# A change to a kernel

A Trainium2 kernel in raw Bass. Each change is traced through the code before it is run; then its result is given, and at the end why.

## The inputs

From the reference program:

~~~python
kernel_name = 'mk_adj_preln_d1_adj_r2_3c8eb3'
_drawn_inputs = setup_inputs
def setup_inputs(seed: int=0):
    np.random.seed(seed)
    _w = jnp.asarray
    def _rec_inputs():
        import jax
        import jax.numpy as jnp
        _gk = jax.random.key(seed)
        x = 7.22e-05 + 1 * jax.random.normal(jax.random.fold_in(_gk, 1), (32, 256, 256), jnp.float32)
        _a = jax.random.bernoulli(jax.random.fold_in(_gk, 2), 0.015625, (256, 256))
        _a = jnp.logical_or(_a, jnp.swapaxes(_a, -1, -2))
        _a = jnp.logical_or(_a, jnp.eye(256, dtype=bool))
        _af = _a.astype(jnp.float32)
        _af = _af * jax.random.uniform(jax.random.fold_in(_gk, 3), (256, 256), jnp.float32, 0.05, 0.00390622)
        adj = _af
        return (x, adj)
    x, adj = _rec_inputs()
    def _L0_gnn_setup():
        import jax, jax.numpy as jnp
        import numpy as np
        B, N, D, T = (64, 128, 256, 3)
        def _lin(v, W, b):
            return jnp.einsum('...i,oi->...o', v, W) + b
        key = jax.random.key(seed)
        ks = jax.random.split(key, 12)
        s2 = 1.0 / np.sqrt(2 * D)
        s1 = 1.0 / np.sqrt(D)
        return {'x': jax.random.normal(ks[0], (B, N, D), jnp.float32), 'in_mat': jax.random.uniform(ks[1], (N, N), jnp.float32) / N, 'out_mat': jax.random.uniform(ks[2], (N, N), jnp.float32) / N, 'w3_w': jax.random.normal(ks[3], (D, 2 * D), jnp.float32) * s2, 'w3_b': jnp.zeros((D,), jnp.float32), 'u3_w': jax.random.normal(ks[4], (D, D), jnp.float32) * s1, 'u3_b': jnp.zeros((D,), jnp.float32), 'w4_w': jax.random.normal(ks[5], (D, 2 * D), jnp.float32) * s2, 'w4_b': jnp.zeros((D,), jnp.float32), 'w5_w': jax.random.normal(ks[6], (D, 2 * D), jnp.float32) * s2, 'w5_b': jnp.zeros((D,), jnp.float32), 'u5_w': jax.random.normal(ks[7], (D, D), jnp.float32) * s1, 'u5_b': jnp.zeros((D,), jnp.float32)}
    _L0_gnn_all = _L0_gnn_setup()
    _L0_gnn_in = {k: v for k, v in _L0_gnn_all.items() if k in ('w3_w', 'w3_b', 'u3_w', 'u3_b', 'w4_w', 'w4_b', 'w5_w', 'w5_b', 'u5_w', 'u5_b')}
    del _L0_gnn_all
    return {'x': x, 'adj': adj, 'L0_gnn_w3_w': _L0_gnn_in['w3_w'], 'L0_gnn_w3_b': _L0_gnn_in['w3_b'], 'L0_gnn_u3_w': _L0_gnn_in['u3_w'], 'L0_gnn_u3_b': _L0_gnn_in['u3_b'], 'L0_gnn_w4_w': _L0_gnn_in['w4_w'], 'L0_gnn_w4_b': _L0_gnn_in['w4_b'], 'L0_gnn_w5_w': _L0_gnn_in['w5_w'], 'L0_gnn_w5_b': _L0_gnn_in['w5_b'], 'L0_gnn_u5_w': _L0_gnn_in['u5_w'], 'L0_gnn_u5_b': _L0_gnn_in['u5_b']}
def setup_inputs(seed=0):
    import zlib
    import numpy as np
    out = dict(_drawn_inputs(seed))
    spreads = {'L0_gnn_w3_b': (0.0, 0.586),
     'L0_gnn_u3_b': (0.0, 0.511),
     'L0_gnn_w4_b': (0.0, 0.8),
     'L0_gnn_w5_b': (0.0, 0.1),
     'L0_gnn_u5_b': (0.0, 0.1)}
    factors = {'L0_gnn_w4_w': 6.146}
    for name, (base, spread) in spreads.items():
        noise = np.random.default_rng([zlib.crc32(name.encode()), seed]).standard_normal(out[name].shape)
        drawn = base * np.exp(spread * noise) if base else spread * noise
        out[name] = jnp.asarray(drawn.astype(out[name].dtype))
    for name, factor in factors.items():
        out[name] = (out[name] * factor).astype(out[name].dtype)
    return out
~~~

## The kernel

This version passes the check below.

~~~python
from contextlib import ExitStack
import concourse.bass as bass
from concourse import mybir
F32 = mybir.dt.float32
F32R = mybir.dt.float32r
ALU = mybir.AluOpType
ACT = mybir.ActivationFunctionType
P = 128
EPS = 1e-5
ADJ, U3, W4, W5, W34, U5 = range(6)
def gnn_kernel(nc, x, adj, w3_w, w3_b, u3_w, u3_b, w4_w, w4_b, w5_w, w5_b, u5_w, u5_b, out):
    NBATCH, N, D = x.shape
    STEPS = 3
    GB = 512 // N
    ROWS = GB * N
    KC = D // P
    NCH = N // P
    RB = GB * NCH
    GROUPS = NBATCH // GB
    PAIRS = GROUPS // 2
    SEGS = 2 * STEPS
    LAST = PAIRS * SEGS - 1
    BK = 32
    BP = P // BK
    assert D == 256 and N == 256 and GROUPS % 2 == 0
    x_rows = x.rearrange("(g b) (p c) d -> g p b (c d)", b=GB, c=NCH)
    out_rows = out.rearrange("(g b) (p c) d -> g p b (c d)", b=GB, c=NCH)
    with ExitStack() as ctx:
        def sb(name, shape, dt=F32):
            return ctx.enter_context(nc.sbuf_tensor(name, shape, dt))
        def psum(name, shape):
            return ctx.enter_context(nc.psum_tensor(name, shape, F32))
        def sem(name):
            return ctx.enter_context(nc.semaphore(name))
        ident = sb("ident", [P, P])
        neg_half = sb("neg_half", [P, RB])
        warm = sb("warm", [P, 1])
        w_nat = {k: sb(f"{k}_nat", [P, KC, 2 * D]) for k in ("w3", "w4", "w5")}
        u_nat = {k: sb(f"{k}_nat", [P, KC, D]) for k in ("u3", "u5")}
        adj_nat = sb("adj_nat", [P, NCH, N])
        w_sum = {k: sb(f"{k}_sum", [P, KC, D]) for k in ("w3", "w4", "w5")}
        w_diff = sb("w_diff", [P, KC, D])
        mat_hi = sb("mat_hi", [P, 6, KC, D], F32R)
        mat_lo = sb("mat_lo", [P, 6, KC, D], F32R)
        bias_rows = sb("bias_rows", [5 * KC, P])
        bias_cols = sb("bias_cols", [P, 5 * KC])
        bias_z = sb("bias_z", [P, KC])
        bias_r = sb("bias_r", [P, KC])
        bias_h = sb("bias_h", [P, KC])
        x_in = [sb(f"x_in{q}", [P, RB, D]) for q in range(2)]
        x_keep = [sb(f"x_keep{q}", [P, RB, D]) for q in range(2)]
        normed = [sb(f"normed{q}", [P, RB, D]) for q in range(2)]
        nat_hi = [sb(f"nat_hi{q}", [P, RB, D], F32R) for q in range(2)]
        nat_lo = [sb(f"nat_lo{q}", [P, RB, D], F32R) for q in range(2)]
        hT = [sb(f"hT{q}", [P, KC, ROWS]) for q in range(2)]
        hT_hi = [sb(f"hT_hi{q}", [P, KC, ROWS], F32R) for q in range(2)]
        hT_lo = [sb(f"hT_lo{q}", [P, KC, ROWS], F32R) for q in range(2)]
        y_out = [sb(f"y_out{q}", [P, RB, D]) for q in range(2)]
        a_hi = sb("a_hi", [P, KC, ROWS], F32R)
        a_lo = sb("a_lo", [P, KC, ROWS], F32R)
        r = sb("r", [P, KC, ROWS])
        rh = sb("rh", [P, KC, ROWS])
        rh_hi = sb("rh_hi", [P, KC, ROWS], F32R)
        rh_lo = sb("rh_lo", [P, KC, ROWS], F32R)
        z = sb("z", [P, KC, ROWS])
        hv = sb("hv", [P, KC, ROWS])
        delta = sb("delta", [P, KC, ROWS])
        blocks = sb("blocks", [P, BP, KC, RB, BK])
        moved = sb("moved", [P, BP, KC, RB, BK])
        bounce = nc.dram_tensor("bounce", [P, BP, KC * RB * BK], F32, kind="Internal").ap()
        stats = sb("stats", [P, RB, 6])
        mean2 = sb("mean2", [P, RB])
        mdiff = sb("mdiff", [P, RB])
        msq = sb("msq", [P, RB])
        m2sum = sb("m2sum", [P, RB])
        mean = sb("mean", [P, RB])
        var = sb("var", [P, RB])
        rstd = sb("rstd", [P, RB])
        ps_a = psum("ps_a", [P, KC, ROWS])
        ps_r = psum("ps_r", [P, KC, ROWS])
        ps_h = psum("ps_h", [P, KC, ROWS])
        ps_t = psum("ps_t", [P, 2, ROWS])
        loaded = {k: sem(f"{k}_loaded") for k in ("adj", "u3", "w4", "w5", "w3", "u5")}
        b_loaded = sem("b_loaded")
        x_loaded = [sem("x_loaded_a"), sem("x_loaded_b")]
        y_free = [sem("y_free_a"), sem("y_free_b")]
        ident_zero = sem("ident_zero")
        ident_ready = sem("ident_ready")
        w_summed = sem("w_summed")
        mat_turned = sem("mat_turned")
        mat_hi_ready = sem("mat_hi_ready")
        mat_ready = sem("mat_ready")
        bias_turned = sem("bias_turned")
        bias_copied = sem("bias_copied")
        bias_ready = sem("bias_ready")
        tables_in = sem("tables_in")
        agg_done = sem("agg_done")
        r_pre_done = sem("r_pre_done")
        z_pre_done = sem("z_pre_done")
        hv_pre_done = sem("hv_pre_done")
        a_hi_ready = sem("a_hi_ready")
        a_split = sem("a_split")
        r_ready = sem("r_ready")
        z_ready = sem("z_ready")
        hv_ready = sem("hv_ready")
        rh_ready = sem("rh_ready")
        rh_hi_ready = sem("rh_hi_ready")
        rh_split = sem("rh_split")
        delta_ready = sem("delta_ready")
        zdelta_ready = sem("zdelta_ready")
        hT_new = sem("hT_new")
        hT_hi_ready = sem("hT_hi_ready")
        hT_split = sem("hT_split")
        nat_hi_ready = sem("nat_hi_ready")
        nat_split = sem("nat_split")
        blocks_ready = sem("blocks_ready")
        bounced = sem("bounced")
        moved_in = sem("moved_in")
        turned = sem("turned")
        turn_taken = sem("turn_taken")
        stat_step = sem("stat_step")
        rstd_ready = sem("rstd_ready")
        normed_ready = sem("normed_ready")
        y_ready = sem("y_ready")
        x_kept = [sem("x_kept_a"), sem("x_kept_b")]
        def seg(pair, j):
            return pair * SEGS + j
        def new_group(pair, j):
            return 2 * pair + (1 if j == 0 else 2)
        STAT_STEPS = 6
        def triple(pe, dst, st_hi, st_lo, mv_hi, mv_lo, first, last):
            pe.matmul(dst, st_hi, mv_hi, start=first, stop=False, skip_group_check=True)
            pe.matmul(dst, st_hi, mv_lo, start=False, stop=False, skip_group_check=True)
            return pe.matmul(dst, st_lo, mv_hi, start=False, stop=last, skip_group_check=True)
        def product(pe, dst, mat, o, mv_hi, mv_lo, k, first, last):
            cols = slice(o * P, (o + 1) * P)
            return triple(pe, dst[:, o, :], mat_hi[:, mat, k, cols], mat_lo[:, mat, k, cols],
                          mv_hi[:, k, :], mv_lo[:, k, :], first, last)
        def mat_bank(i):
            return (ps_r, ps_h, ps_t)[i // 2][:, i % 2, :].rearrange("p (k o) -> p k o", k=KC)
        def moved_chunk(k):
            return moved[:, :, k].rearrange("p q b f -> p b q f")
        def chunk(t, k):
            return t[:, :, k * P:(k + 1) * P].rearrange("p b (q f) -> p b q f", f=BK)
        def bits(t):
            return t.bitcast(F32)
        block = ctx.enter_context(nc.Block())
        @block.sync
        def _(sp):
            def batches(t):
                return t[:].rearrange("p (b c) d -> p b (c d)", b=GB)
            for q in range(2):
                sp.sem_inc(y_free[q], 16)
            sp.dma_start(batches(x_in[0]), x_rows[0]).then_inc(x_loaded[0], 16)
            sp.dma_start(adj_nat[:], adj.rearrange("(p c) m -> p c m", c=NCH)).then_inc(loaded["adj"], 16)
            for k, w, t in (("u3", u3_w, u_nat["u3"]), ("w4", w4_w, w_nat["w4"]), ("w5", w5_w, w_nat["w5"]),
                            ("w3", w3_w, w_nat["w3"]), ("u5", u5_w, u_nat["u5"])):
                sp.dma_start(t[:], w.rearrange("(c p) d -> p c d", p=P)).then_inc(loaded[k], 16)
            sp.dma_start(batches(x_in[1]), x_rows[1]).then_inc(x_loaded[1], 16)
            def load_next(pair, q):
                sp.wait_ge(x_kept[q], pair + 1)
                sp.dma_start(batches(x_in[q]), x_rows[2 * (pair + 1) + q]).then_inc(x_loaded[q], 16)
            def store(pair, q):
                sp.wait_ge(y_ready, 2 * pair + q + 1)
                sp.dma_start(out_rows[2 * pair + q], batches(y_out[q])).then_inc(y_free[q], 16)
            def move_blocks(s):
                for k in range(KC):
                    sp.wait_ge(blocks_ready, 2 * s + k + 1)
                    sp.dma_start(bounce[:, :, k * RB * BK:(k + 1) * RB * BK],
                                 blocks[:, :, k].rearrange("p w b f -> p w (b f)")).then_inc(bounced, 16)
                sp.wait_ge(bounced, 16 * KC * (s + 1))
                for w in range(BP):
                    sp.dma_start(moved[w * BK:(w + 1) * BK].rearrange("i q k b f -> i q (k b f)"),
                                 bounce.rearrange("(q i) w e -> w i q e", i=BK)[w]).then_inc(moved_in, 16)
            def segment(pair, j, more=True):
                s, q = seg(pair, j), j % 2
                move_blocks(s - 1)
                if j in (2, 3) and more:
                    load_next(pair, q)
                if j == SEGS - 1:
                    store(pair, 0)
                if j == 0:
                    store(pair - 1, 1)
            with sp.Fori(0, PAIRS - 1) as pair:
                for j in range(1, SEGS):
                    segment(pair, j)
                segment(pair + 1, 0)
            for j in range(1, SEGS):
                segment(PAIRS - 1, j, more=False)
            for b in range(GB):
                sp.wait_ge(y_ready, GROUPS + b)
                sp.dma_start(out_rows[GROUPS - 1][:, b], batches(y_out[1])[:, b]).then_inc(y_free[1], 16)
            sp.wait_ge(y_free[0], 16 * (PAIRS + 1))
            sp.wait_ge(y_free[1], 16 * (PAIRS + GB))
        @block.gpsimd
        def _(pool):
            nc.gpsimd.memset(ident[:], 0.0).then_inc(ident_zero, 1)
            pool.wait_ge(ident_zero, 1)
            nc.gpsimd.affine_select(out=ident[:], in_=ident[:], compare_op=ALU.not_equal, fill=1.0, base=0,
                                    pattern=[[-1, P]], channel_multiplier=1).then_inc(ident_ready, 1)
            nc.gpsimd.memset(neg_half[:], -0.5).then_inc(ident_ready, 1)
            pool.wait_ge(ident_ready, 2)
            with pool.Fori(0, GROUPS) as group:
                pool.wait_ge(stat_step, group * STAT_STEPS + STAT_STEPS)
                nc.gpsimd.tensor_tensor(rstd[:], var[:], neg_half[:], ALU.pow).then_inc(rstd_ready, 1)
        @block.tensor
        def _(pe):
            def turn_matrix(i, rows):
                for k in range(KC):
                    for o in range(KC):
                        t = pe.transpose(mat_bank(i)[:, k, o * P:(o + 1) * P], rows(o, k), ident[:])
                t.then_inc(mat_turned, 1)
            def turn_new(group, q):
                pe.wait_ge(normed_ready, group + 1)
                for k in range(KC):
                    for b in range(RB):
                        t = pe.transpose(ps_t[:, k, b * P:(b + 1) * P], normed[q][:, b, k * P:(k + 1) * P], ident[:])
                    t.then_inc(turned, 1)
            def turn_last():
                pe.wait_ge(turn_taken, 2 * GROUPS)
                pe.wait_ge(hT_new, 2 * LAST + 2)
                for b in range(RB):
                    for k in range(KC):
                        at = (b % 2) * D + k * P
                        t = pe.transpose(ps_t[:, b // 2, at:at + P], hT[1][:, k, b * P:(b + 1) * P], ident[:])
                    if b % 2 == 1:
                        t.then_inc(turned, 1)
            def segment(pair, j, tail=True, new=False):
                s, q = seg(pair, j), j % 2
                start = not tail
                if tail:
                    pe.wait_ge(a_split, 2 * s)
                else:
                    pe.wait_ge(mat_ready, ADJ + 1)
                    pe.wait_ge(bias_copied, 1)
                for c in range(KC):
                    pe.wait_ge(nat_split, 2 * s + c + 1)
                    cols = slice(c * P, (c + 1) * P)
                    for b in range(GB):
                        for m in range(NCH):
                            mm = triple(pe, ps_a[:, c, b * N:(b + 1) * N],
                                        nat_hi[q][:, b * NCH + m, cols], nat_lo[q][:, b * NCH + m, cols],
                                        mat_hi[:, ADJ, m, :], mat_lo[:, ADJ, m, :], m == 0, m == NCH - 1)
                    mm.then_inc(agg_done, 1)
                if start:
                    pe.wait_ge(w_summed, 2)
                    turn_matrix(W5, lambda o, k: w_sum["w5"][:, o, k * P:(k + 1) * P])
                    pe.wait_ge(mat_ready, U3 + 1)
                pe.wait_ge(hT_split, 2 * s + 2)
                if tail:
                    pe.wait_ge(z_ready, 2 * s)
                for o in range(KC):
                    for k in range(KC):
                        product(pe, ps_r, U3, o, hT_hi[q], hT_lo[q], k, k == 0, False)
                if start:
                    pe.wait_ge(mat_ready, W4 + 1)
                for o in range(KC):
                    for k in range(KC):
                        if o == 0:
                            pe.wait_ge(a_split, 2 * s + k + 1)
                        mm = product(pe, ps_r, W4, o, a_hi, a_lo, k, False, k == KC - 1)
                    mm.then_inc(r_pre_done, 1)
                if tail:
                    pe.wait_ge(hv_ready, 2 * s)
                else:
                    pe.wait_ge(turn_taken, 2)
                    pe.wait_ge(w_summed, 4)
                    turn_matrix(W34, lambda o, k: w_diff[:, o, k * P:(k + 1) * P])
                    pe.wait_ge(loaded["u5"], 16)
                    turn_matrix(U5, lambda o, k: u_nat["u5"][:, o, k * P:(k + 1) * P])
                    pe.wait_ge(mat_ready, W5 + 1)
                for o in range(KC):
                    for k in range(KC):
                        product(pe, ps_h, W5, o, a_hi, a_lo, k, k == 0, False)
                if start:
                    pe.wait_ge(mat_ready, W34 + 1)
                for o in range(KC):
                    pe.wait_ge(r_ready, 2 * s + o + 1)
                    for k in range(KC):
                        mm = product(pe, ps_r, W34, o, a_hi, a_lo, k, False, k == KC - 1)
                    mm.then_inc(z_pre_done, 1)
                if start:
                    pe.wait_ge(mat_ready, U5 + 1)
                if new:
                    group = new_group(pair, j)
                    pe.wait_ge(turn_taken, 2 * group)
                    turn_new(group, 1 - q)
                for o in range(KC):
                    for k in range(KC):
                        if o == 0:
                            pe.wait_ge(rh_split, 2 * s + k + 1)
                        mm = product(pe, ps_h, U5, o, rh_hi, rh_lo, k, False, k == KC - 1)
                    mm.then_inc(hv_pre_done, 1)
            pe.wait_ge(ident_ready, 1)
            pe.wait_ge(b_loaded, 5 * 16)
            pe.transpose(ps_a[:, 0, 0:5 * KC], bias_rows[:], ident[0:5 * KC, 0:5 * KC]).then_inc(bias_turned, 1)
            pe.wait_ge(loaded["adj"], 16)
            turn_matrix(ADJ, lambda o, k: adj_nat[:, o, k:N:NCH])
            pe.wait_ge(loaded["u3"], 16)
            turn_matrix(U3, lambda o, k: u_nat["u3"][:, o, k * P:(k + 1) * P])
            turn_new(0, 0)
            pe.wait_ge(w_summed, 1)
            turn_matrix(W4, lambda o, k: w_sum["w4"][:, o, k * P:(k + 1) * P])
            segment(0, 0, tail=False, new=True)
            with pe.Fori(0, PAIRS - 1) as pair:
                for j in range(1, SEGS):
                    segment(pair, j, new=j == SEGS - 1)
                segment(pair + 1, 0, new=True)
            for j in range(1, SEGS):
                segment(PAIRS - 1, j)
            turn_last()
        @block.scalar
        def _(act):
            def split_new(group, q):
                act.wait_ge(normed_ready, group + 1)
                nc.scalar.activation(nat_hi[q][:], normed[q][:], ACT.Relu).then_inc(nat_hi_ready, 2)
            def take_new(q, group):
                for k in range(KC):
                    act.wait_ge(turned, 2 * group + k + 1)
                    nc.scalar.activation(hT_hi[q][:, k, :], ps_t[:, k, :], ACT.Relu).then_inc(hT_hi_ready, 1)
                    nc.scalar.activation(hT[q][:, k, :], ps_t[:, k, :], ACT.Relu).then_inc(turn_taken, 1)
            def split_matrix(i):
                act.wait_ge(mat_turned, i + 1)
                nc.scalar.activation(mat_hi[:, i], mat_bank(i), ACT.Copy).then_inc(mat_hi_ready, 1)
            def keep_x(pair, q, s):
                act.wait_ge(zdelta_ready, 2 * (s - 1))
                act.wait_ge(normed_ready, 2 * pair + q + 1)
                act.wait_ge(x_loaded[q], 16 * (pair + 1))
                nc.scalar.activation(x_keep[q][:], x_in[q][:], ACT.Copy).then_inc(x_kept[q], 1)
            def segment(pair, j, tail=True, new=False, more=True):
                s, q = seg(pair, j), j % 2
                last_step = j in (0, SEGS - 1)
                if j in (2, 3):
                    keep_x(pair, q, s)
                for c in range(KC):
                    act.wait_ge(agg_done, 2 * s + c + 1)
                    nc.scalar.activation(a_hi[:, c, :], ps_a[:, c, :], ACT.Copy).then_inc(a_hi_ready, 1)
                if not tail:
                    split_matrix(W5)
                if tail and not last_step:
                    act.wait_ge(hT_new, 2 * s)
                    nc.scalar.activation(hT_hi[1 - q][:], hT[1 - q][:], ACT.Copy).then_inc(hT_hi_ready, 2)
                if tail:
                    act.wait_ge(rh_ready, 2 * s)
                for o in range(KC):
                    act.wait_ge(r_pre_done, 2 * s + o + 1)
                    nc.scalar.activation(r[:, o, :], ps_r[:, o, :], ACT.Sigmoid,
                                         bias=bias_r[:, o:o + 1]).then_inc(r_ready, 1)
                if not tail:
                    split_matrix(W34)
                    split_matrix(U5)
                for c in range(KC):
                    act.wait_ge(rh_ready, 2 * s + c + 1)
                    nc.scalar.activation(rh_hi[:, c, :], rh[:, c, :], ACT.Copy).then_inc(rh_hi_ready, 1)
                if tail and not last_step:
                    act.wait_ge(moved_in, 16 * BP * s)
                    for k in range(KC):
                        nc.scalar.activation(chunk(nat_hi[1 - q], k), moved_chunk(k),
                                             ACT.Copy).then_inc(nat_hi_ready, 1)
                if not tail:
                    split_new(1, 1)
                if j >= SEGS - 2 and more:
                    split_new(2 * (pair + 1) + q, q)
                if tail:
                    act.wait_ge(zdelta_ready, 2 * s)
                for o in range(KC):
                    act.wait_ge(z_pre_done, 2 * s + o + 1)
                    nc.scalar.activation(z[:, o, :], ps_r[:, o, :], ACT.Sigmoid,
                                         bias=bias_z[:, o:o + 1]).then_inc(z_ready, 1)
                if new:
                    if tail:
                        act.wait_ge(blocks_ready, 2 * s)
                    take_new(1 - q, new_group(pair, j))
                for o in range(KC):
                    act.wait_ge(hv_pre_done, 2 * s + o + 1)
                    nc.scalar.activation(hv[:, o, :], ps_h[:, o, :], ACT.Tanh,
                                         bias=bias_h[:, o:o + 1]).then_inc(hv_ready, 1)
            for i, b in enumerate((w3_b, u3_b, w4_b, w5_b, u5_b)):
                act.dma_start(bias_rows[i * KC:(i + 1) * KC, :], b.rearrange("(c p) -> c p", p=P)).then_inc(b_loaded, 16)
            act.wait_ge(ident_ready, 2)
            nc.scalar.activation(warm[:], neg_half[:, 0:1], ACT.Sigmoid).then_inc(tables_in, 1)
            split_matrix(ADJ)
            split_matrix(U3)
            split_new(0, 0)
            take_new(0, 0)
            split_matrix(W4)
            act.wait_ge(bias_ready, 3)
            segment(0, 0, tail=False, new=True)
            with act.Fori(0, PAIRS - 1) as pair:
                for j in range(1, SEGS):
                    segment(pair, j, new=j == SEGS - 1)
                segment(pair + 1, 0, new=True)
            for j in range(1, SEGS):
                segment(PAIRS - 1, j, more=False)
        @block.vector
        def _(dve):
            def measure(group, pair, q):
                step = lambda n: group * STAT_STEPS + n
                dve.wait_ge(x_loaded[q], 16 * (pair + 1))
                for b in range(RB):
                    last = nc.vector.bn_stats(stats[:, b, :], x_in[q][:, b, :])
                last.then_inc(stat_step, 1)
                dve.wait_ge(stat_step, step(1))
                nc.vector.tensor_tensor(mean2[:], stats[:, :, 1], stats[:, :, 4], ALU.add)
                nc.vector.tensor_tensor(mdiff[:], stats[:, :, 1], stats[:, :, 4], ALU.subtract)
                nc.vector.tensor_tensor(m2sum[:], stats[:, :, 2], stats[:, :, 5], ALU.add).then_inc(stat_step, 1)
                dve.wait_ge(stat_step, step(2))
                nc.vector.tensor_tensor(msq[:], mdiff[:], mdiff[:], ALU.mult).then_inc(stat_step, 1)
                nc.vector.tensor_scalar(mean[:], mean2[:], 0.5, None, ALU.mult).then_inc(stat_step, 1)
                dve.wait_ge(stat_step, step(4))
                nc.vector.tensor_scalar(msq[:], msq[:], 0.25, EPS, ALU.mult, ALU.add).then_inc(stat_step, 1)
                dve.wait_ge(stat_step, step(5))
                nc.vector.scalar_tensor_tensor(out=var[:], in0=m2sum[:], scalar=1.0 / D, in1=msq[:],
                                               op0=ALU.mult, op1=ALU.add).then_inc(stat_step, 1)
            def normalise(group, q):
                dve.wait_ge(rstd_ready, group + 1)
                for b in range(RB):
                    last = nc.vector.tensor_scalar(normed[q][:, b, :], x_in[q][:, b, :], mean[:, b:b + 1],
                                                   rstd[:, b:b + 1], ALU.subtract, ALU.mult)
                last.then_inc(normed_ready, 1)
            def split_new(group, q, s):
                dve.wait_ge(normed_ready, group + 1)
                dve.wait_ge(nat_hi_ready, 2 * s + 2)
                nc.vector.scalar_tensor_tensor(out=nat_lo[q][:], in0=normed[q][:], scalar=0.0, in1=bits(nat_hi[q][:]),
                                               op0=ALU.max, op1=ALU.subtract).then_inc(nat_split, 2)
            def split_matrix(i):
                dve.wait_ge(mat_hi_ready, i + 1)
                nc.vector.tensor_tensor(mat_lo[:, i], mat_bank(i), bits(mat_hi[:, i]),
                                        ALU.subtract).then_inc(mat_ready, 1)
            def take_new(q, s, group):
                for k in range(KC):
                    dve.wait_ge(hT_hi_ready, 2 * s + k + 1)
                    dve.wait_ge(turn_taken, 2 * group + k + 1)
                    nc.vector.tensor_tensor(hT_lo[q][:, k, :], hT[q][:, k, :], bits(hT_hi[q][:, k, :]),
                                            ALU.subtract).then_inc(hT_split, 1)
            def make_delta(s, q, c):
                dve.wait_ge(hv_ready, 2 * s + c + 1)
                nc.vector.tensor_tensor(delta[:, c, :], hv[:, c, :], hT[q][:, c, :],
                                        ALU.subtract).then_inc(delta_ready, 1)
            def make_zdelta(s, c):
                dve.wait_ge(delta_ready, 2 * s + c + 1)
                nc.vector.tensor_tensor(delta[:, c, :], z[:, c, :], delta[:, c, :],
                                        ALU.mult).then_inc(zdelta_ready, 1)
            def make_state(s, q, c):
                dve.wait_ge(zdelta_ready, 2 * s + c + 1)
                nc.vector.tensor_tensor(hT[q][:, c, :], hT[q][:, c, :], delta[:, c, :],
                                        ALU.add).then_inc(hT_new, 1)
            def split_a(s, c):
                dve.wait_ge(a_hi_ready, 2 * s + c + 1)
                nc.vector.tensor_tensor(a_lo[:, c, :], ps_a[:, c, :], bits(a_hi[:, c, :]),
                                        ALU.subtract).then_inc(a_split, 1)
            def split_state(s, q):
                dve.wait_ge(hT_hi_ready, 2 * s + 2)
                nc.vector.tensor_tensor(hT_lo[q][:], hT[q][:], bits(hT_hi[q][:]), ALU.subtract).then_inc(hT_split, 2)
            def make_blocks(s, q, k):
                dve.wait_ge(hT_new, 2 * s + k + 1)
                nc.vector.transpose(blocks[:, :, k].rearrange("p w b f -> p b w f"),
                                    hT[q][:, k, :].rearrange("p (b w i) -> p b w i", b=RB,
                                                             i=BK)).then_inc(blocks_ready, 1)
            def take_state(s, q):
                dve.wait_ge(moved_in, 16 * BP * (s - 1))
                for k in range(KC):
                    dve.wait_ge(nat_hi_ready, 2 * s + k + 1)
                    nc.vector.tensor_tensor(chunk(nat_lo[q], k), moved_chunk(k), chunk(bits(nat_hi[q][:]), k),
                                            ALU.subtract).then_inc(nat_split, 1)
            def add_x(pair, q, s):
                dve.wait_ge(y_free[q], 16 * (pair + 1))
                dve.wait_ge(moved_in, 16 * BP * (s + 1))
                for k in range(KC):
                    last = nc.vector.tensor_tensor(chunk(y_out[q], k), moved_chunk(k), chunk(x_keep[q], k), ALU.add)
                last.then_inc(y_ready, 1)
            def add_x_last():
                dve.wait_ge(y_free[1], 16 * PAIRS)
                for b in range(GB):
                    dve.wait_ge(turned, 2 * GROUPS + b + 1)
                    nc.vector.tensor_tensor(y_out[1][:, NCH * b:NCH * (b + 1), :],
                                            ps_t[:, b, :].rearrange("p (c d) -> p c d", d=D),
                                            x_keep[1][:, NCH * b:NCH * (b + 1), :], ALU.add).then_inc(y_ready, 1)
            def segment(pair, j, tail=True, new=False, more=True):
                s, q = seg(pair, j), j % 2
                last_step = j in (0, SEGS - 1)
                if tail:
                    make_delta(s - 1, 1 - q, 0)
                    make_zdelta(s - 1, 0)
                    make_state(s - 1, 1 - q, 0)
                    split_a(s, 0)
                    make_delta(s - 1, 1 - q, 1)
                    make_blocks(s - 1, 1 - q, 0)
                    split_a(s, 1)
                    make_zdelta(s - 1, 1)
                    make_state(s - 1, 1 - q, 1)
                    make_blocks(s - 1, 1 - q, 1)
                else:
                    for c in range(KC):
                        split_a(s, c)
                    split_matrix(W5)
                    measure(1, 0, 1)
                    normalise(1, 1)
                if tail and not last_step:
                    split_state(s + 1, 1 - q)
                for c in range(KC):
                    dve.wait_ge(r_ready, 2 * s + c + 1)
                    nc.vector.tensor_tensor(rh[:, c, :], r[:, c, :], hT[q][:, c, :], ALU.mult).then_inc(rh_ready, 1)
                if not tail:
                    split_matrix(W34)
                    split_matrix(U5)
                for c in range(KC):
                    dve.wait_ge(rh_hi_ready, 2 * s + c + 1)
                    nc.vector.tensor_tensor(rh_lo[:, c, :], rh[:, c, :], bits(rh_hi[:, c, :]),
                                            ALU.subtract).then_inc(rh_split, 1)
                if not tail:
                    split_new(1, 1, 1)
                if j in (3, 4) and more:
                    measure(2 * (pair + 1) + 1 - q, pair + 1, 1 - q)
                    normalise(2 * (pair + 1) + 1 - q, 1 - q)
                if tail and not last_step:
                    take_state(s + 1, 1 - q)
                elif tail:
                    add_x(pair if j else pair - 1, 1 - q, s - 1)
                if j >= SEGS - 2 and more:
                    split_new(2 * (pair + 1) + q, q, seg(pair + 1, q))
                if new:
                    take_new(1 - q, s + 1, new_group(pair, j))
            def sum_halves(k):
                dve.wait_ge(loaded[k], 16)
                nc.vector.tensor_tensor(w_sum[k][:], w_nat[k][:, :, 0:D], w_nat[k][:, :, D:2 * D],
                                        ALU.add).then_inc(w_summed, 1)
            measure(0, 0, 0)
            dve.wait_ge(bias_turned, 1)
            nc.vector.tensor_copy(bias_cols[:], ps_a[:, 0, 0:5 * KC]).then_inc(bias_copied, 1)
            dve.wait_ge(bias_copied, 1)
            b_w3, b_u3, b_w4, b_w5, b_u5 = (bias_cols[:, i * KC:(i + 1) * KC] for i in range(5))
            nc.vector.tensor_tensor(bias_z[:], b_w3, b_u3, ALU.add).then_inc(bias_ready, 1)
            nc.vector.tensor_tensor(bias_r[:], b_w4, b_u3, ALU.add).then_inc(bias_ready, 1)
            nc.vector.tensor_tensor(bias_h[:], b_w5, b_u5, ALU.add).then_inc(bias_ready, 1)
            normalise(0, 0)
            split_matrix(ADJ)
            split_matrix(U3)
            sum_halves("w4")
            split_new(0, 0, 0)
            sum_halves("w5")
            take_new(0, 0, 0)
            sum_halves("w3")
            split_matrix(W4)
            dve.wait_ge(w_summed, 3)
            nc.vector.tensor_tensor(w_diff[:], w_sum["w3"][:], w_sum["w4"][:], ALU.subtract).then_inc(w_summed, 1)
            segment(0, 0, tail=False, new=True)
            with dve.Fori(0, PAIRS - 1) as pair:
                for j in range(1, SEGS):
                    segment(pair, j, new=j == SEGS - 1)
                segment(pair + 1, 0, new=True)
            for j in range(1, SEGS):
                segment(PAIRS - 1, j, more=False)
            for c in range(KC):
                make_delta(LAST, 1, c)
                make_zdelta(LAST, c)
                make_state(LAST, 1, c)
            add_x_last()
_INS = ["x", "adj", "L0_gnn_w3_w", "L0_gnn_w3_b", "L0_gnn_u3_w", "L0_gnn_u3_b", "L0_gnn_w4_w", "L0_gnn_w4_b",
        "L0_gnn_w5_w", "L0_gnn_w5_b", "L0_gnn_u5_w", "L0_gnn_u5_b"]
def kernel(**inputs):
    import numpy as _np
    import concourse.bacc as _bacc
    from concourse import mybir as _mybir
    from concourse.bass_utils import run_bass_kernel_spmd as _run
    nc = _bacc.Bacc("TRN2", target_bir_lowering=False, num_devices=1)
    arrays, args = {}, []
    for name in _INS:
        a = _np.ascontiguousarray(inputs[name])
        arrays[f"in_{name}"] = a
        args.append(nc.dram_tensor(f"in_{name}", a.shape, _mybir.dt.from_np(a.dtype), kind="ExternalInput").ap())
    x = inputs["x"]
    args.append(nc.dram_tensor("out_x", x.shape, _mybir.dt.from_np(_np.dtype("float32")), kind="ExternalOutput").ap())
    gnn_kernel(nc, *args)
    r = _run(nc, [arrays], core_ids=[0])
    return r.results[0]["out_x"]
~~~

## The check

Each version is built for the chip and then run in the instruction-level simulator with its race detector on. The run must end, and the outputs must be finite and agree with the reference within bounds. A version can fail by a data race, a semaphore race, a deadlock, NaN or inf, wrong values, a read of memory that it has not written, or a refusal by the build. The simulator fills memory that was never written with NaN and refuses most reads of bytes that still belong to an earlier tile. The race detector takes semaphore waits and drains, with what follows from them, as order. Queue order serves between TensorE's matmuls and transposes, except in the row-tile case below; on another engine it does not order a compute instruction's write after an earlier compute instruction's read, whatever the distance. It also counts as data races, when nothing orders them, two engines on one PSUM bank and 32-partition quadrant, reads included; two matmuls from different row tiles of one tiling mode into one bank and quadrant; and two Pool instructions in which different Q7 cores both read or both write the same 16 partitions, the cores being counted from each operand's start partition. A wait on an engine's compute instruction covers its earlier compute instructions. Most reads of SBUF or PSUM bytes last written under another tensor's name are refused, padding included.

## Change 1, to the kernel above

~~~diff
--- before.py
+++ after.py
@@ -111,9 +111,9 @@
         hT_new = sem("hT_new")
         hT_hi_ready = sem("hT_hi_ready")
         hT_split = sem("hT_split")
+        blocks_ready = sem("blocks_ready")
         nat_hi_ready = sem("nat_hi_ready")
         nat_split = sem("nat_split")
-        blocks_ready = sem("blocks_ready")
         bounced = sem("bounced")
         moved_in = sem("moved_in")
         turned = sem("turned")
@@ -121,10 +121,14 @@
         stat_step = sem("stat_step")
         rstd_ready = sem("rstd_ready")
         normed_ready = sem("normed_ready")
+        new_nat_hi_ready = sem("new_nat_hi_ready")
+        new_nat_split = sem("new_nat_split")
         y_ready = sem("y_ready")
         x_kept = [sem("x_kept_a"), sem("x_kept_b")]
         def seg(pair, j):
             return pair * SEGS + j
+        def moved_before(pair, j):
+            return pair * (SEGS - 2) + j - 2
         def new_group(pair, j):
             return 2 * pair + (1 if j == 0 else 2)
         STAT_STEPS = 6
@@ -225,16 +229,18 @@
                         t = pe.transpose(ps_t[:, b // 2, at:at + P], hT[1][:, k, b * P:(b + 1) * P], ident[:])
                     if b % 2 == 1:
                         t.then_inc(turned, 1)
-            def segment(pair, j, tail=True, new=False):
+            def aggregate(pair, j, start):
                 s, q = seg(pair, j), j % 2
-                start = not tail
-                if tail:
-                    pe.wait_ge(a_split, 2 * s)
-                else:
+                if start:
                     pe.wait_ge(mat_ready, ADJ + 1)
                     pe.wait_ge(bias_copied, 1)
+                else:
+                    pe.wait_ge(a_split, 2 * s)
+                if j < 2:
+                    pe.wait_ge(new_nat_split, 2 * pair + q + 1)
                 for c in range(KC):
-                    pe.wait_ge(nat_split, 2 * s + c + 1)
+                    if j >= 2:
+                        pe.wait_ge(nat_split, 2 * moved_before(pair, j) + c + 1)
                     cols = slice(c * P, (c + 1) * P)
                     for b in range(GB):
                         for m in range(NCH):
@@ -242,24 +248,30 @@
                                         nat_hi[q][:, b * NCH + m, cols], nat_lo[q][:, b * NCH + m, cols],
                                         mat_hi[:, ADJ, m, :], mat_lo[:, ADJ, m, :], m == 0, m == NCH - 1)
                     mm.then_inc(agg_done, 1)
+            def segment(pair, j, tail=True, new=False):
+                s, q = seg(pair, j), j % 2
+                start = not tail
                 if start:
+                    aggregate(pair, j, start)
                     pe.wait_ge(w_summed, 2)
                     turn_matrix(W5, lambda o, k: w_sum["w5"][:, o, k * P:(k + 1) * P])
                     pe.wait_ge(mat_ready, U3 + 1)
                 pe.wait_ge(hT_split, 2 * s + 2)
-                if tail:
-                    pe.wait_ge(z_ready, 2 * s)
-                for o in range(KC):
+                for o in range(KC):
+                    if tail:
+                        pe.wait_ge(z_ready, 2 * (s - 1) + o + 1)
                     for k in range(KC):
+                        if tail and (o, k) == (1,1):
+                            aggregate(pair, j, start)
                         product(pe, ps_r, U3, o, hT_hi[q], hT_lo[q], k, k == 0, False)
                 if start:
                     pe.wait_ge(mat_ready, W4 + 1)
-                for o in range(KC):
-                    for k in range(KC):
-                        if o == 0:
-                            pe.wait_ge(a_split, 2 * s + k + 1)
+                for k in range(KC):
+                    pe.wait_ge(a_split, 2 * s + k + 1)
+                    for o in range(KC):
                         mm = product(pe, ps_r, W4, o, a_hi, a_lo, k, False, k == KC - 1)
-                    mm.then_inc(r_pre_done, 1)
+                        if k == KC - 1:
+                            mm.then_inc(r_pre_done, 1)
                 if tail:
                     pe.wait_ge(hv_ready, 2 * s)
                 else:
@@ -313,7 +325,7 @@
         def _(act):
             def split_new(group, q):
                 act.wait_ge(normed_ready, group + 1)
-                nc.scalar.activation(nat_hi[q][:], normed[q][:], ACT.Relu).then_inc(nat_hi_ready, 2)
+                nc.scalar.activation(nat_hi[q][:], normed[q][:], ACT.Relu).then_inc(new_nat_hi_ready, 1)
             def take_new(q, group):
                 for k in range(KC):
                     act.wait_ge(turned, 2 * group + k + 1)
@@ -352,6 +364,8 @@
                 for c in range(KC):
                     act.wait_ge(rh_ready, 2 * s + c + 1)
                     nc.scalar.activation(rh_hi[:, c, :], rh[:, c, :], ACT.Copy).then_inc(rh_hi_ready, 1)
+                if j >= SEGS - 2 and more:
+                    split_new(2 * (pair + 1) + q, q)
                 if tail and not last_step:
                     act.wait_ge(moved_in, 16 * BP * s)
                     for k in range(KC):
@@ -359,8 +373,6 @@
                                              ACT.Copy).then_inc(nat_hi_ready, 1)
                 if not tail:
                     split_new(1, 1)
-                if j >= SEGS - 2 and more:
-                    split_new(2 * (pair + 1) + q, q)
                 if tail:
                     act.wait_ge(zdelta_ready, 2 * s)
                 for o in range(KC):
@@ -418,11 +430,11 @@
                     last = nc.vector.tensor_scalar(normed[q][:, b, :], x_in[q][:, b, :], mean[:, b:b + 1],
                                                    rstd[:, b:b + 1], ALU.subtract, ALU.mult)
                 last.then_inc(normed_ready, 1)
-            def split_new(group, q, s):
+            def split_new(group, q):
                 dve.wait_ge(normed_ready, group + 1)
-                dve.wait_ge(nat_hi_ready, 2 * s + 2)
+                dve.wait_ge(new_nat_hi_ready, group + 1)
                 nc.vector.scalar_tensor_tensor(out=nat_lo[q][:], in0=normed[q][:], scalar=0.0, in1=bits(nat_hi[q][:]),
-                                               op0=ALU.max, op1=ALU.subtract).then_inc(nat_split, 2)
+                                               op0=ALU.max, op1=ALU.subtract).then_inc(new_nat_split, 1)
             def split_matrix(i):
                 dve.wait_ge(mat_hi_ready, i + 1)
                 nc.vector.tensor_tensor(mat_lo[:, i], mat_bank(i), bits(mat_hi[:, i]),
@@ -457,10 +469,10 @@
                 nc.vector.transpose(blocks[:, :, k].rearrange("p w b f -> p b w f"),
                                     hT[q][:, k, :].rearrange("p (b w i) -> p b w i", b=RB,
                                                              i=BK)).then_inc(blocks_ready, 1)
-            def take_state(s, q):
-                dve.wait_ge(moved_in, 16 * BP * (s - 1))
-                for k in range(KC):
-                    dve.wait_ge(nat_hi_ready, 2 * s + k + 1)
+            def take_state(s, q, n):
+                dve.wait_ge(moved_in, 16 * BP * (s + 1))
+                for k in range(KC):
+                    dve.wait_ge(nat_hi_ready, 2 * n + k + 1)
                     nc.vector.tensor_tensor(chunk(nat_lo[q], k), moved_chunk(k), chunk(bits(nat_hi[q][:]), k),
                                             ALU.subtract).then_inc(nat_split, 1)
             def add_x(pair, q, s):
@@ -482,14 +494,14 @@
                 if tail:
                     make_delta(s - 1, 1 - q, 0)
                     make_zdelta(s - 1, 0)
+                    make_delta(s - 1, 1 - q, 1)
                     make_state(s - 1, 1 - q, 0)
+                    make_zdelta(s - 1, 1)
+                    make_blocks(s - 1, 1 - q, 0)
+                    make_state(s - 1, 1 - q, 1)
                     split_a(s, 0)
-                    make_delta(s - 1, 1 - q, 1)
-                    make_blocks(s - 1, 1 - q, 0)
+                    make_blocks(s - 1, 1 - q, 1)
                     split_a(s, 1)
-                    make_zdelta(s - 1, 1)
-                    make_state(s - 1, 1 - q, 1)
-                    make_blocks(s - 1, 1 - q, 1)
                 else:
                     for c in range(KC):
                         split_a(s, c)
@@ -509,16 +521,17 @@
                     nc.vector.tensor_tensor(rh_lo[:, c, :], rh[:, c, :], bits(rh_hi[:, c, :]),
                                             ALU.subtract).then_inc(rh_split, 1)
                 if not tail:
-                    split_new(1, 1, 1)
+                    split_new(1, 1)
                 if j in (3, 4) and more:
                     measure(2 * (pair + 1) + 1 - q, pair + 1, 1 - q)
+                if j >= SEGS - 2 and more:
+                    split_new(2 * (pair + 1) + q, q)
+                if j in (3, 4) and more:
                     normalise(2 * (pair + 1) + 1 - q, 1 - q)
                 if tail and not last_step:
-                    take_state(s + 1, 1 - q)
+                    take_state(s - 1, 1 - q, moved_before(pair, j + 1))
                 elif tail:
                     add_x(pair if j else pair - 1, 1 - q, s - 1)
-                if j >= SEGS - 2 and more:
-                    split_new(2 * (pair + 1) + q, q, seg(pair + 1, q))
                 if new:
                     take_new(1 - q, s + 1, new_group(pair, j))
             def sum_halves(k):
@@ -537,7 +550,7 @@
             split_matrix(ADJ)
             split_matrix(U3)
             sum_halves("w4")
-            split_new(0, 0, 0)
+            split_new(0, 0)
             sum_halves("w5")
             take_new(0, 0, 0)
             sum_halves("w3")
~~~

### Trace

1. Hunks in order.
 - `blocks_ready` is allocated earlier; `new_nat_hi_ready`, `new_nat_split` and `moved_before(pair, j)` are added.
 - PE: the aggregation becomes `aggregate`, with new waits on `new_nat_split` and `nat_split`, writing ps_a banks 0 and 1.
 - PE `segment`: U3 products precede aggregation in tail segments, `z_ready` is waited per bank, aggregation sits before product (1,1), and W4 runs k-outer.
 - ACT: `split_new` increments `new_nat_hi_ready` by 1 and moves before the moved-state copy.
 - DVE `split_new`: waits and increments the new semaphores. `take_state` takes `n`.
 - DVE tail: delta, state, blocks and split_a are reordered. `split_new` moves between `measure` and `normalise`.

2. Counting the state semaphores. ACT increments `nat_hi_ready` only under `if tail and not last_step`, so for j=1..4, two per segment and eight per pair. DVE calls `take_state(s - 1, 1 - q, moved_before(pair, j + 1))`: for pair 0, j=1 gives n=0, j=4 gives n=3; for pair 1, j=1 gives n=4. The waits are `2 * n + k + 1`, so 1,2 up to 7,8, then 9,10. PE at j=2 of pair 0 waits `2 * moved_before(0,2) + c + 1` = 1,2, and at j=5 waits 7,8. At pair 7 (PAIRS=8), j=5, n=31 and the waits are 63,64, which equals 8·8. All agree.

3. Counting the new-group semaphores. ACT splits group 0, group 1 in segment (0,0), then `2 * (pair + 1) + q` at j=4 (2) and j=5 (3). Each adds one, so group g brings the count to g+1, the wait on DVE. PE for j<2 waits `2 * pair + q + 1`: 1 at (0,0), 2 at (0,1), 3 at (1,0), 4 at (1,1). With PAIRS=8 the last is 16 at (7,1), and `more=False` stops further splits. One engine increments each semaphore.

4. Does the `moved_in` wait change? Formerly `take_state(s + 1)` waited `16 * BP * (s - 1)` on its argument, hence 16·BP·s. Now the argument is s-1 and the wait is `16 * BP * (s + 1)`, again 16·BP·s. After `move_blocks(s - 1)` the count is exactly that, so the data are those of step s-1.

5. Can U3 of segment s overwrite ps_r while ACT still reads it for z? `psum("ps_r", [P, KC, ROWS])` has 512 fp32 per o, one bank each. The wait `z_ready, 2 * (s - 1) + o + 1` is 1 for o=0 and 2 for o=1 at s=1. ACT increments after reading bank o. While PE writes bank 0, ACT may read bank 1; the Trainium skill's PSUM page makes collisions a matter of bank and quadrant, so different banks do not meet. The o=1 wait lies before product (1,0), which opens bank 1.

6. Does aggregation in the middle of bank 1's group spoil accumulation? U3 (1,0) carries `first=True` on ps_r bank 1; aggregation's `start` touches ps_a banks only. By the same page a first matmul clears only its own 2 KiB bank. Then (1,1) continues with start False. Bank 0's group was fully opened before. No bits are lost.

7. W4 k-outer: k=0 for o=0,1, then k=1 for o=0,1 with `r_pre_done` on each. The first increment comes when bank 0 has all its terms; PE then writes bank 1 while ACT reads bank 0. The total stays two per segment. The wait `a_split, 2 * s + k + 1` precedes each k, covering both a_hi and a_lo, since split_a waited `a_hi_ready`. W34 still waits `r_ready` before touching its bank again.

8. Could moving aggregation behind `hT_split` close a wait cycle? PE in segment s needs `hT_split` 2s+2: `split_state(s + 1, ...)` or `take_new(1 - q, s + 1, ...)` in DVE's segment s-1. It also needs z_ready 2s from ACT segment s-1, a_split 2s from DVE s-1, and nat_split or new_nat_split from DVE s-1 or earlier. None needs DVE or ACT of segment s. DVE's segment s first needs hv of s-1, produced at the end of PE's s-1. ACT's `keep_x` waits zdelta 2(s-1), older still. There is no cycle here.

9. The new DVE order: delta0, zdelta0, delta1, state0, zdelta1, blocks0, state1, split_a0, blocks1, split_a1. Each counter still goes up c0 then c1. `make_zdelta(1)` waits delta_ready 2(s-1)+2; `make_state(0)` waits zdelta 2(s-1)+1; blocks wait hT_new. Is writing delta[:,1] safe against the previous `make_state` read? Blocks1 of the previous segment waited hT_new for that write, which covers the read. hT[:,1] is read by delta1, and state1 waits zdelta1, later than delta1.
 ACT needs hT_new 2s for hT_hi only after a_hi, and state1 precedes split_a0, so no block arises.

10. a_hi and a_lo against PE reads of segment s-1: ACT waits agg_done of s, and those matmuls now stand after the U3 products of s, still behind all of s-1's products. Matmuls complete in program order per the skill's TensorE page. DVE's split_a follows a_hi_ready. ps_a is rewritten only after `a_split, 2 * s`. Closed by that wait.

11. The moved ACT `split_new` at j=4 writes nat_hi[0], which PE's aggregation of the same segment reads. ACT already waited agg_done 2s+2 for a_hi. DVE's earlier read of nat_hi[0] in `take_state` at j=3 preceded nat_split, which that aggregation waited. At j=5 the same holds for nat_hi[1].

12. The moved DVE `split_new` writes nat_lo[q] after `new_nat_hi_ready, group + 1`, which follows agg_done through ACT. Its normed source: group 2 is normalised at j=3 and split at j=4; group 3 is normalised at j=4 and split at j=5. At j=4 it reads normed[0] while the following `normalise` writes normed[1]. ACT's split_new needs no DVE work later than rh, so the pair cannot deadlock. Between measure and normalise nothing touches mean, var or rstd.

13. nat_hi[1-q] and nat_lo[1-q] in the moved-state path: ACT writes after agg_done of s, hence after PE's s-1 read. At j=1 it overwrites nat_hi[0], last read by DVE `split_new` for that pair; PE's j=0 aggregation waited new_nat_split first. nat_lo follows nat_hi_ready. Could dropping the shared counter remove an order used elsewhere? Only PE and DVE wait on these, and both were counted above.

14. moved, blocks and bounce: SP waits blocks_ready, incremented by DVE after the previous segment's take_state or add_x, itself after ACT's nat_hi_ready where ACT read moved. DVE rewrites blocks only after the previous moved_in wait. ACT's `take_new` wait on blocks_ready 2s still covers both transposes' reads of hT[1-q], and at last steps no `split_state` reads it.

15. Weighing: counts match at first, middle and last trips, no operand changes kind, and two extra semaphores stay below the 256 on the core, of which some are reserved. The riskiest new access is the U3 write into ps_r ahead of aggregation; `pe.wait_ge(z_ready, 2 * (s - 1) + o + 1)` closes it per bank. No fault was found; the forecast is that it passes.

Verdict before the run: it passes the check (chance of passing: 93 in 100).

### Result

The version passed the check.

## Why change 1 passed

A near version failed with a data race:

~~~text
RaceCondition: Single-core race (core 0)
READ(nat_lo1) without proper synchronization with prior op WRITE(nat_lo1) which is DVE instruction #154, but this READ is only synchronized with DVE instructions through #149.
Prior Instruction I-2487 : DVE TensorTensor wait:S[nat_hi_ready]>=R[DVE_tmp_2484] out=[dt.float32r@nat_lo1_set:[[1024, 128], [256, 4], [1, 128]]] in=[dt.float32@moved_set:[[1024, 128], [32, 4], [256, 4], [1, 32]], dt.float32@nat_hi1_set:[[1024, 128], [256, 4], [1, 128]]] op=AluOpType.subtract  update:S[nat_split]++1
[cut]
~~~

From that version to this one (the hunks that bear on the fault; 5 others are left out):

~~~diff
--- before.py
+++ after.py
@@ -122,8 +122,12 @@
         rstd_ready = sem("rstd_ready")
         normed_ready = sem("normed_ready")
+        new_nat_hi_ready = sem("new_nat_hi_ready")
+        new_nat_split = sem("new_nat_split")
         y_ready = sem("y_ready")
         x_kept = [sem("x_kept_a"), sem("x_kept_b")]
         def seg(pair, j):
             return pair * SEGS + j
+        def moved_before(pair, j):
+            return pair * (SEGS - 2) + j - 2
         def new_group(pair, j):
             return 2 * pair + (1 if j == 0 else 2)
@@ -232,6 +237,9 @@
                 else:
                     pe.wait_ge(a_split, 2 * s)
+                if j < 2:
+                    pe.wait_ge(new_nat_split, 2 * pair + q + 1)
                 for c in range(KC):
-                    pe.wait_ge(nat_split, 2 * s + c + 1)
+                    if j >= 2:
+                        pe.wait_ge(nat_split, 2 * moved_before(pair, j) + c + 1)
                     cols = slice(c * P, (c + 1) * P)
                     for b in range(GB):
@@ -318,5 +326,5 @@
             def split_new(group, q):
                 act.wait_ge(normed_ready, group + 1)
-                nc.scalar.activation(nat_hi[q][:], normed[q][:], ACT.Relu).then_inc(nat_hi_ready, 2)
+                nc.scalar.activation(nat_hi[q][:], normed[q][:], ACT.Relu).then_inc(new_nat_hi_ready, 1)
             def take_new(q, group):
                 for k in range(KC):
@@ -423,9 +431,9 @@
                                                    rstd[:, b:b + 1], ALU.subtract, ALU.mult)
                 last.then_inc(normed_ready, 1)
-            def split_new(group, q, s):
+            def split_new(group, q):
                 dve.wait_ge(normed_ready, group + 1)
-                dve.wait_ge(nat_hi_ready, 2 * s + 2)
+                dve.wait_ge(new_nat_hi_ready, group + 1)
                 nc.vector.scalar_tensor_tensor(out=nat_lo[q][:], in0=normed[q][:], scalar=0.0, in1=bits(nat_hi[q][:]),
-                                               op0=ALU.max, op1=ALU.subtract).then_inc(nat_split, 2)
+                                               op0=ALU.max, op1=ALU.subtract).then_inc(new_nat_split, 1)
             def split_matrix(i):
                 dve.wait_ge(mat_hi_ready, i + 1)
@@ -462,8 +470,8 @@
                                     hT[q][:, k, :].rearrange("p (b w i) -> p b w i", b=RB,
                                                              i=BK)).then_inc(blocks_ready, 1)
-            def take_state(s, q):
-                dve.wait_ge(moved_in, 16 * BP * (s - 1))
-                for k in range(KC):
-                    dve.wait_ge(nat_hi_ready, 2 * s + k + 1)
+            def take_state(s, q, n):
+                dve.wait_ge(moved_in, 16 * BP * (s + 1))
+                for k in range(KC):
+                    dve.wait_ge(nat_hi_ready, 2 * n + k + 1)
                     nc.vector.tensor_tensor(chunk(nat_lo[q], k), moved_chunk(k), chunk(bits(nat_hi[q][:]), k),
                                             ALU.subtract).then_inc(nat_split, 1)
@@ -514,13 +522,13 @@
                                             ALU.subtract).then_inc(rh_split, 1)
                 if not tail:
-                    split_new(1, 1, 1)
+                    split_new(1, 1)
                 if j in (3, 4) and more:
                     measure(2 * (pair + 1) + 1 - q, pair + 1, 1 - q)
                 if j >= SEGS - 2 and more:
-                    split_new(2 * (pair + 1) + q, q, seg(pair + 1, q))
+                    split_new(2 * (pair + 1) + q, q)
                 if j in (3, 4) and more:
                     normalise(2 * (pair + 1) + 1 - q, 1 - q)
                 if tail and not last_step:
-                    take_state(s + 1, 1 - q)
+                    take_state(s - 1, 1 - q, moved_before(pair, j + 1))
                 elif tail:
                     add_x(pair if j else pair - 1, 1 - q, s - 1)
~~~

The weak spot is the DVE order at `j = 4`: `split_new`, writing `nat_lo[0]` for the next pair, now precedes `take_state`, writing `nat_lo[1]` for the next segment.

In the near version both increment `nat_split`. Counted for pair 0: groups 0 and 1 give 4, and `take_state` at `j = 1, 2, 3` gives 10. At `j = 4`, `split_new` then gives 12 and `take_state` gives 14. PE's aggregation at `j = 5` waited for `2 * s + c + 1`, that is 11 and 12, which `split_new` already meets. PE could read `nat_lo[1]` before the subtract wrote it.

The message names that pair: a read of `nat_lo1` against the DVE subtract that updates `nat_split`, instruction #154, with synchronization only through #149. The gap fits `split_new` followed by four `normalise` instructions, an inference from the code.

This version gives `split_new` its own `new_nat_split`. Only `take_state` increments `nat_split`, twice for each of `j = 1..4`, so at `j = 5` the waits `2 * moved_before(pair, j) + c + 1` are 7 and 8, met only by the `j = 4` subtracts. The deciding rule, from the check and the code's counts, is that a wait for a count that compute instructions raise covers the increments needed to reach it and their engine's earlier compute instructions, but no later increment.

On a chip. No chip run of this version is shown, and a pass in the simulator leaves that open.

The trace in hindsight. The forecast was right. Steps 2 and 3 decided it: separate counters, recounted as 7 and 8 for pair 0 at `j = 5`, 63 and 64 for pair 7, and `new_nat_split` reaching 16. Two sentences are too wide: step 10 places the aggregation after the U3 products, though product (1,1) follows it, and step 12 says that nothing touches `var` or `rstd` between `measure` and `normalise`, though Pool reads `var` and writes `rstd` there, which `normalise` waits for through `rstd_ready`. Step 13 asked whether dropping the shared counter loses an order, but not what the reordered DVE calls would do with it still shared, and step 15 put the greatest risk at `z_ready`; the near run shows that the `nat_split` counts carry at least as much. The pass settles, for the simulator, the doubts of steps 8 to 14 about cycles and reuse of `nat_hi`, `nat_lo`, `delta` and `blocks`. No step rested on left-out lines.

To carry over. When producers that increment one shared semaphore are reordered, recount which producer's increment meets each wait; if the waiter needs a particular one, a separate counter with its own index formula must be checked at first, middle and last trips.
